# A change to a kernel

A Trainium2 kernel in raw Bass. Each change is traced through the code before it is run; then its result is given, and at the end why.

## The inputs

From the reference program:

~~~python
kernel_name = 'mk_gnn_ffn_d1_gnn_r32_8a2679'
~~~

The reference program's inputs, by name, type and shape:

~~~text
x: float32 [3125, 256]
src: int32 [53125]
dst: int32 [53125]
L0_gnn_W: float32 [256, 256]
L0_ffn_router_w: float32 [8, 256]
L0_ffn_w1: float32 [8, 256, 256]
L0_ffn_b1: float32 [8, 256]
L0_ffn_w2: float32 [8, 256, 256]
L0_ffn_b2: float32 [8, 256]
~~~

## The kernel

This version passes the check below. Parts that the changes do not touch are left out, as marked.

~~~python
import concourse.bass as bass
from concourse import mybir
from contextlib import ExitStack
F32 = mybir.dt.float32
F16 = mybir.dt.float16
I32 = mybir.dt.int32
U32 = mybir.dt.uint32
ALU = mybir.AluOpType
ACT = mybir.ActivationFunctionType
AXX = mybir.AxisListType.X
P = 128
def gnn_moe(nc, x, src, dst, W, router_w, w1, b1, w2, b2, out):
    N, D = x.shape
    E = src.shape[0]
    NE = router_w.shape[0]
    KD = D // P
    NT = -(-N // P)
# ... lines 18 to 27 left out
    SPT = GPT // SETW
# ... lines 29 to 32 left out
    NS = NT * SPT
    BT = 5
    NB = NT // BT
# ... lines 36 to 46 left out
    MAXR = -(-EP // WIN)
    EPS = 1e-5
    CONSTS = 14
    assert NT % BT == 0 and NB % 2 == 1 and EP >= E and KD == 2 and NT * P == NP
    ctx = ExitStack()
    with ctx:
        def sb(name, shape, dt):
            return ctx.enter_context(nc.sbuf_tensor(name, shape, dt))
        def sem(name):
            return ctx.enter_context(nc.semaphore(name))
        X = sb("X", [P, NT, D], F32)
        identf = sb("identf", [P, P], F32)
        identh = sb("identh", [P, P], F16)
        WT = sb("WT", [P, KD, D], F32)
# ... lines 61 to 65 left out
        emax = sb("emax", [P, 2, 2 * NE], F32)
        etop = sb("etop", [2 * NE, 4], F32)
        eexp = sb("eexp", [2 * NE, 2], I32)
        epow = sb("epow", [2 * NE, 4], I32)
        ediag = sb("ediag", [2 * NE, 4, 2 * NE], F32)
# ... lines 71 to 76 left out
        stats = sb("stats", [P, NT, 6], F32)
        mean = sb("mean", [P, NT], F32)
        rstd = sb("rstd", [P, NT], F32)
        lt1 = sb("lt1", [P, NT], F32)
        lt2 = sb("lt2", [P, NT], F32)
        xn = sb("xn", [P, 5, D], F32)
        xT = sb("xT", [P, 5, KD, P], F32)
        turned = (xT, xn[:].rearrange("p q (k n) -> p q k n", k=KD))
        Wsb = xT[:, 0:KD, :, :].rearrange("p h k n -> p h (k n)")
        rw = xT[0:NE, KD, :, :].rearrange("p k n -> p (k n)")
        b1s = xT[0:NE, KD + 1, :, :].rearrange("p k n -> p (k n)")
# ... lines 88 to 102 left out
        GT = 8
        REG = NP + P
# ... lines 105 to 108 left out
        MUL = BT * NE
# ... lines 110 to 113 left out
        wparts = half(NE * 2 * 2 * KD * D).rearrange("p (e o s w) -> p e o s w", e=NE, o=2, s=2)
        xn2 = half(2 * BT * D * 2).bitcast(F32).rearrange("p (t d) -> p t d", d=D)
# ... lines 116 to 125 left out
        def lay(base, first, end):
            at = [first]
            def piece(rows, shape, dt):
# ... lines 129 to 132 left out
                v = base[0:rows, at[0] // 2:(at[0] + size) // 2]
                at[0] += size
                assert at[0] <= end
# ... lines 136 to 164 left out
        wf = second[:, 0:2 * NE * 2 * KD * D].bitcast(F32).rearrange("p (e o w) -> p e o w", e=NE, o=2)
        wpass = arena[:, 0:2 * NE * 2 * KD * D].bitcast(F32).rearrange("p (e o w) -> p e o w", e=NE, o=2)
        assert NE * 2 * KD * D * 4 <= SECOND
# ... lines 168 to 179 left out
        moe = lay(arena, MOE, 2 * ARENA)
# ... lines 181 to 199 left out
        hot2 = moe(P, [BT, NE], F32)
        picked = moe(P, [BT, NE], F32)
        ranks = moe(P, [BT, NE], F32)
        hots16 = moe(P, [BT, NE], F16)
        carry = moe(P, [NE], F32)
        carry16 = moe(P, [2, NE], F16)
        m12 = moe(P, [4, BT], F32)
# ... lines 207 to 213 stand in the diff
        tsel2 = moe(P, [MT, NE], F32)
        tab = moe(P, [8, MT], F32)
        zrow = moe(P, [ROW // 2], I32)
        badI = moe(P, [MT], I32)
        infos = moe(P, [MT, 2], F32)
        otherI = moe(P, [MT], I32)
        samef = moe(P, [MT], F32)
        idxI = moe(P, [MT], I32)
        b1t = moe(P, [KD, MT], F32)
        spread = moe(P, [4, 2 * NE], F32)
# ... lines 224 to 237 left out
        roundsI = sb("roundsI", [1, 1], I32)
        gbase = sb("gbase", [P, NG], F32)
        keytab = sb("keytab", [P, NT, GROUP], F16)
        iotaf = sb("iotaf", [P, P], F32)
        iotah = sb("iotah", [P, P], F16)
        ones = sb("ones", [2 * NE, P], F32)
        zerosh = sb("zerosh", [P, P], F16)
# ... lines 245 to 250 stand in the diff
        ybuf = nc.dram_tensor("expert_rows", [2 * NP, D], F32, kind="Internal").ap()
        edge_table = nc.dram_tensor("edge_table", [TAB, 1], F32, kind="Internal").ap()
        s_pad = sem("pads_written")
        s_edges = sem("edges_loaded")
        s_x = sem("x_loaded")
        s_w = sem("small_weights_loaded")
        s_b2 = sem("output_biases_loaded")
        s_const = sem("constants_ready")
        s_v = sem("vector_chain")
# ... lines 260 to 278 left out
        s_var = sem("variance_ready")
        s_sum = sem("row_sums_ready")
        s_std = sem("std_ready")
# ... lines 282 to 299 left out
        s_cc = sem("counts_copied")
# ... lines 301 to 303 left out
        s_aa = sem("aggregates_added")
        s_window = sem("window_starts_seen")
        s_round_end = sem("round_done")
        s_vr = sem("vector_chain_in_rounds")
        s_stat = sem("tile_statistics_done")
        s_disp = [sem(f"chunks_dispatched_{u}") for u in range(RB)]
        s_xt = [sem(f"tile_rows_loaded_{u}") for u in range(XR)]
# ... lines 311 to 316 stand in the diff
        s_lg = sem("logits_in_psum")
        s_ex = sem("shifted_logits_ready")
        s_exd = sem("exponentials_ready")
        s_hs = sem("picked_experts_ready")
        s_rk = sem("ranks_in_psum")
        s_pos = sem("row_positions_ready")
        s_xup = sem("residual_rows_added")
        s_xhi = sem("first_row_parts_ready")
        s_xlo = sem("second_row_parts_ready")
# ... lines 326 to 328 left out
        s_erow = sem("largest_expert_weights_in_psum")
        s_epow = sem("powers_of_two_ready")
        s_espread = sem("powers_of_two_in_psum")
# ... lines 332 to 346 left out
        s_planes = [sem(f"expert_rows_loaded_{c}") for c in range(NB)]
# ... lines 348 to 352 left out
        CB = 4
# ... lines 354 to 356 left out
        AGR = NB * NT
# ... lines 358 to 360 left out
        SHIFT = BT + 1
        AFTER_SET = {1: 0, 3: 1, 5: 2, 7: 3}
        XUP = float(1 << 11)
        LAG = 2
        TABS = 13
# ... lines 366 to 369 left out
        EXPO = float(127 + 15 + 126 - (D.bit_length() - 1))
        def expert_values(engine, tensor, g, top):
            return nc.values_load_multi_w_load_instructions(
                tensor[0:1, g * GT:(g + 1) * GT], engines=(engine,), min_val=0, max_val=top,
                skip_runtime_bounds_check_because="the list of tiles is clamped where it is made")[1]
        def half_slot(q):
# ... lines 376 to 385 stand in the diff
            AHEAD = 2
            for q in range(AHEAD):
                rows(0, q)
            with eng.Fori(0, NT // 5 - 1) as i:
                for q in range(5):
                    n = q + AHEAD
# ... lines 392 to 397 left out
        def chunk_at(t):
            return ((t - SHIFT) // BT, (t - SHIFT) % BT) if t >= SHIFT else None
# ... lines 400 to 404 left out
        def _(sp):
# ... lines 406 to 417 left out
            for a in range(0, FULL, 6):
                sp.dma_start(X[:, a:a + 6, :],
                             x[a * P:(a + 6) * P, :].rearrange("(t p) c -> p t c", p=P)).then_inc(s_x, 16)
            cut = TAIL // 16 * 16
            sp.dma_start(X[0:cut, FULL, :], x[FULL * P:FULL * P + cut, :]).then_inc(s_x, 16)
            sp.dma_start(X[cut:TAIL, FULL, :], x[FULL * P + cut:N, :]).then_inc(s_x, 16)
# ... lines 424 to 428 left out
            for o, dram in enumerate((w1, w2)):
                for e in range(NE):
                    sp.dma_start(wpass[:, e, o, :].rearrange("p (k c) -> p k c", k=KD),
                                 dram[e, :, :].rearrange("(k p) c -> p k c", p=P)).then_inc(s_wpass, 16)
            sp.wait_ge(s_rounds, 1)
            R = sp.value_load(roundsI[0:1, 0:1], min_val=1, max_val=MAXR)
            with sp.Fori(0, R) as r:
                for t in range(NT):
                    sp.wait_ge(s_cc, r * NS + (t + 1) * SPT + CB)
# ... lines 438 to 441 left out
            sp.wait_ge(s_cnt, R * NS + CF)
            def load_expert(e):
                for o, dram in enumerate((w1, w2)):
                    sp.dma_start(wf[:, bass.ds(e, 1), o, :].rearrange("p a (k c) -> p (a k) c", k=KD),
# ... lines 446 to 449 left out
            sp.wait_ge(s_tabs, TABS)
# ... lines 451 to 457 left out
            ends = nc.values_load_multi_w_load_instructions(
                tailI[0:1, :], engines=(mybir.EngineType.SP,), min_val=0, max_val=NE * REG,
                skip_runtime_bounds_check_because="an expert has at most as many rows as there are nodes")[1]
# ... lines 461 to 463 left out
            for u in range(RB):
                sp.wait_ge(s_disp[u], 16 * 2 * BT * len(range(u, NB, RB)))
# ... lines 466 to 471 left out
            for g in range(NGR):
                at = expert_values(mybir.EngineType.SP, rowI, g, NE * REG)
                for u in range(GT // 2):
                    load_rows(g * GT + u, at[u])
                for u in range(0, GT, 2):
                    load_notes(sp, g * GT + u, at[u])
                for u in range(GT // 2, GT):
                    load_rows(g * GT + u, at[u])
# ... lines 480 to 483 left out
            for c in range(NB):
                sp.dma_start(yplanes[:, c * BT:(c + 1) * BT, :, :], planes[:, c * BT:(c + 1) * BT, :, :]).then_inc(s_planes[c], 16)
            for c in range(NB):
                sp.wait_ge(s_fin, (c + 1) * BT)
                n = BT if c < NB - 1 else BT - 1
                t = c * BT
                sp.dma_start(out[t * P:(t + n) * P, :].rearrange("(t p) c -> p t c", p=P),
                             X[:, t:t + n, :]).then_inc(s_out, 16)
            sp.dma_start(out[FULL * P:FULL * P + cut, :], X[0:cut, FULL, :]).then_inc(s_out, 16)
            sp.dma_start(out[FULL * P + cut:N, :], X[cut:TAIL, FULL, :]).then_inc(s_out, 16)
            sp.wait_ge(s_out, 16 * (NB + 2))
        @block.gpsimd
        def _(pool):
# ... lines 497 to 500 left out
            pool.memset(X[:, FULL, :], 0.0).then_inc(s_pad, 1)
            pool.sem_inc(s_hadd, HR)
            n = [0]
            def const(ins):
                n[0] += 1
                ins.then_inc(s_const, 1)
# ... lines 507 to 510 left out
            const(pool.memset(identf[:], 0.0))
            pool.wait_ge(s_const, n[0])
            const(pool.affine_select(out=identf[:], in_=identf[:], compare_op=ALU.not_equal, fill=1.0,
                                     base=0, pattern=[[-1, P]], channel_multiplier=1))
            const(pool.memset(ones[:], 1.0))
# ... lines 516 to 523 left out
            const(pool.tensor_copy(identh[:], identf[:]))
# ... lines 525 to 544 left out
            with pool.Fori(0, NT // 5) as i:
                for q in range(5):
                    t = i * 5 + q
                    pool.wait_ge(s_hself, t + 1 + HR)
                    xt = X[:, bass.ds(t, 1), :].rearrange("p o d -> p (o d)")
                    pool.tensor_tensor(xt, xt, hself[:, q, :], ALU.add).then_inc(s_hadd, 1)
            R = pool.value_load(roundsI[0:1, 0:1], min_val=1, max_val=MAXR)
            with pool.Fori(0, R) as r:
# ... lines 553 to 556 left out
            pool.wait_ge(s_wg, R * (16 * NH) + 16 * NH)
            pool.wait_ge(s_aa, R * AGR + AF)
# ... lines 559 to 561 left out
            def table(ins):
                k[0] += 1
                ins.then_inc(s_tabs, 1)
# ... lines 565 to 577 left out
            pool.wait_ge(s_tabs, k[0])
# ... lines 579 to 582 left out
            assert k[0] == TABS
            for c in range(NB):
                pool.wait_ge(s_xhi, (c + 1) * BT)
                pool.wait_ge(s_xlo, (c + 1) * BT)
# ... lines 587 to 593 left out
            for j in range(MT):
# ... lines 595 to 600 left out
                if j == 0:
                    pool.wait_ge(s_xlo, NT)
                if j < NT:
                    pool.tensor_scalar(X[:, j, :], X[:, j, :], xgain[:, j:j + 1], xshift[:, j:j + 1],
                                       ALU.mult, ALU.add).then_inc(s_xup, 1)
        @block.scalar
        def _(act):
            act.sem_inc(s_cc, CB)
# ... lines 609 to 613 left out
            act.activation(WT[:], bank[5][:, :].rearrange("p (k n) -> p k n", k=KD), ACT.Copy).then_inc(s_wTc, 1)
            act.activation(rwT[:], bank[6][:, 0:KD * NE].rearrange("p (k n) -> p k n", k=KD), ACT.Copy).then_inc(s_wTc, 1)
            act.activation(b1T[:], bank[6][:, 64:64 + KD * NE].rearrange("p (k n) -> p k n", k=KD),
                           ACT.Copy).then_inc(s_wTc, 1)
            act.wait_ge(s_x, 16 * (FULL // 6 + 2))
            for t in range(NT):
                act.wait_ge(s_sum, t + 1)
                act.activation(xn[:, t % 5, :], X[:, t, :], ACT.Copy, accum_out=lt1[:, t:t + 1]).then_inc(s_sum, 1)
            act.wait_ge(s_sum, NT + 5)
            act.activation(lt3[:], lt1[:], ACT.Copy, scale=-1.0 / D).then_inc(s_sum, 1)
            act.wait_ge(s_sum, NT + 6)
            for t in range(NT):
                act.wait_ge(s_sum, NT + t + 2)
                act.activation(xn[:, t % 5, :], X[:, t, :], ACT.Square, bias=lt3[:, t:t + 1],
                               accum_out=lt2[:, t:t + 1]).then_inc(s_sum, 1)
            act.wait_ge(s_wpass, 16 * 2 * NE)
            for o in range(2):
                for x in range(NE):
                    act.activation(wpass[:, x, o, :], wpass[:, x, o, :], ACT.Abs,
                                   accum_out=emax[:, 0, o * NE + x:o * NE + x + 1]).then_inc(s_emax, 1)
            act.wait_ge(s_sum, 2 * NT + 6)
            act.activation(lt1[:], lt2[:], ACT.Copy, scale=1.0 / D, bias=EPS).then_inc(s_var, 1)
            act.wait_ge(s_var, 1)
            act.activation(lt2[:], lt1[:], ACT.Sqrt).then_inc(s_std, 1)
            act.wait_ge(s_deg, 1)
            halves = bank[7][0:DL, 0:DH].rearrange("p (t h) -> p t h", h=2)
            for h in range(2):
                act.activation(deg[h * DL:(h + 1) * DL, :], halves[:, :, h], ACT.Sqrt, bias=1.0).then_inc(s_sqrt, 1)
            def copy_rows(i, q):
                act.wait_ge(s_tr, i * 5 + (q + 1 + HR))
                act.activation(xT[:, q, :, :], row_slot(q).rearrange("p (k n) -> p k n", k=KD),
                               ACT.Copy).then_inc(s_xT, 1)
            def copy_features(i, q):
                t = i * 5 + q
                act.wait_ge(s_rs, 1)
                act.wait_ge(s_h, t + 1)
                act.activation(H[:, 0, bass.ds(t, 1), :].rearrange("p o d -> p (o d)"), feat_slot(q),
                               ACT.Copy, scale=rsup[:, bass.ds(t, 1)])
                act.wait_ge(s_rs, 1)
# ... lines 653 to 658 stand in the diff
                    act.wait_ge(s_cnt, r * NS + (t * SPT + g + 1 + CF))
                    act.activation(CNT[:, t % 2, :].rearrange("p (a d) -> p a d", a=NT)[:, :, g * SD:(g + 1) * SD],
                                   bank[g % CB][:, 0:NT * SD].rearrange("p (a d) -> p a d", a=NT),
                                   ACT.Copy).then_inc(s_cc, 1)
            act.wait_ge(s_rounds, 1)
            R = act.value_load(roundsI[0:1, 0:1], min_val=1, max_val=MAXR)
# ... lines 665 to 680 stand in the diff
                for q in range(BT):
                    t = c * BT + q
                    act.activation(rows16[:, c % RB, q, 0:D], xn2[:, t % (2 * BT), :], ACT.Copy,
                                   scale=XUP).then_inc(s_xhi, 1)
            def exponentials(c):
                act.wait_ge(s_ex, c + 1)
                act.activation(probs[:], logits[:], ACT.Exp).then_inc(s_exd, 1)
            def first_parts(c):
                for n in HI[c]:
                    x, o = n // 2, n % 2
                    act.wait_ge(s_es, 1)
# ... lines 692 to 706 stand in the diff
            for u in range(RB):
                act.wait_ge(s_disp[u], 16 * 2 * BT * len(range(u, NB, RB)))
            rows_at = expert_values(mybir.EngineType.Activation, rowI, 0, NE * REG)
            for u in range(1, GT, 2):
                load_notes(act, u, rows_at[u])
            act.wait_ge(s_scal, 1)
            for j in range(MT):
# ... lines 714 to 716 left out
                for f in range(KD):
                    act.activation(hidf[:, j % 2, f * P:(f + 1) * P], bank[j % HB][:, f * P:(f + 1) * P], ACT.Gelu,
                                   bias=b1t[:, f, j:j + 1], scale=tab[:, 0, j:j + 1]).then_inc(s_gelu, 1)
# ... lines 720 to 722 left out
                act.activation(hid[:, j % HB, 0, :], hidf[:, j % 2, :], ACT.Copy,
                               scale=tab[:, 1, j:j + 1]).then_inc(s_hhi, 1)
# ... lines 725 to 731 left out
        def _(dve):
# ... lines 733 to 735 left out
            def link(ins):
                count[0] += 1
                ins.then_inc(s_v, 1)
                dve.wait_ge(s_v, count[0])
# ... lines 740 to 744 left out
            dve.tensor_reduce(chmax[:], eval_[:].rearrange("p (q e) -> p q e", q=EQ), AXX, ALU.max).then_inc(s_val, 1)
            L = EQ * P - 1
            link(dve.tensor_tensor(wide[0:EC, 0:L], fdst[:, 0:L], fdst[:, 1:L + 1], ALU.is_gt))
            link(dve.tensor_reduce(unsorted[:], wide[0:EC, 0:L], AXX, ALU.add))
# ... lines 749 to 755 left out
            for h in range(NH):
                link(dve.tensor_scalar(cmpb[:], bank[1][:, 0:NCH], thr[:, h:h + 1], None, ALU.is_lt))
                last = dve.tensor_reduce(cg[:, h:h + 1], cmpb[:], AXX, ALU.add)
# ... lines 759 to 761 left out
            dve.tensor_reduce(wmax[:, 0:1], Wsb.rearrange("p h c -> p (h c)"), AXX, ALU.max).then_inc(s_wmax, 1)
            dve.tensor_reduce(wmax[:, 1:2], Wsb.rearrange("p h c -> p (h c)"), AXX, ALU.min).then_inc(s_wmax, 1)
            dve.tensor_reduce(bmax[0:NE, 0:1], b1s, AXX, ALU.max)
            link(dve.tensor_reduce(bmax[0:NE, 1:2], b1s, AXX, ALU.min))
# ... lines 766 to 786 left out
            dve.tensor_reduce(wtop[:, 0:1], bank[3][0:1, 0:P], AXX, ALU.max)
            link(dve.tensor_reduce(wtop[:, 1:2], bank[3][0:1, P:2 * P], AXX, ALU.min))
# ... lines 789 to 804 left out
            link(dve.tensor_reduce(ng[:], grow[:], AXX, ALU.add))
# ... lines 806 to 815 left out
            link(dve.tensor_tensor(diff[:, 0:NG - 1], bound[:, 1:NG], bound[:, 0:NG - 1], ALU.subtract))
            o = NH * P
            dve.tensor_reduce(small[:, 0:1], diff[:, 0:NG - 1], AXX, ALU.max)
            link(dve.tensor_tensor(rowm[:, 0:EC - 1], bound[:, o:o + EC - 1], bound[:, o + EC + 1:o + 2 * EC], ALU.is_gt))
            dve.tensor_reduce(small[:, 1:2], rowm[:, 0:EC - 1], AXX, ALU.add)
            link(dve.tensor_reduce(small[:, 2:3], bound[:, o + 2 * EC:o + 3 * EC], AXX, ALU.add))
            link(dve.tensor_tensor(small[:, 3:4], small[:, 1:2], small[:, 2:3], ALU.add))
            link(dve.tensor_scalar(small[:, 4:5], small[:, 3:4], 0.0, float(EP), ALU.is_gt, ALU.mult))
            link(dve.tensor_tensor(small[:, 5:6], small[:, 4:5], small[:, 0:1], ALU.max))
            link(dve.tensor_scalar(kcmp[:], kwin[:], small[:, 5:6], None, ALU.is_lt))
            link(dve.tensor_reduce(small[:, 6:7], kcmp[:], AXX, ALU.add))
            link(dve.tensor_scalar(small[:, 7:8], small[:, 6:7], 1.0, None, ALU.max))
            dve.tensor_copy(roundsI[:], small[:, 7:8]).then_inc(s_rounds, 1)
            source_onehots(DCUT[2], NCH // DB)
# ... lines 830 to 846 stand in the diff
                xt = X[:, bass.ds(t, 1), :].rearrange("p o d -> p (o d)")
                dve.tensor_scalar(xn[:, q, :], xt, mean[:, bass.ds(t, 1)], rstd[:, bass.ds(t, 1)],
                                  ALU.subtract, ALU.mult).then_inc(s_xn, 1)
            def split_features(i, q):
                t = i * 5 + q
                dve.wait_ge(s_hself, t + 1 + HR)
                part = H[:, :, bass.ds(t, 1), :].rearrange("p s o d -> p s (o d)")
                dve.scalar_tensor_tensor(part[:, 1, :], feat_slot(q), rsup[:, bass.ds(t, 1)], part[:, 0, :],
                                         ALU.mult, ALU.subtract).then_inc(s_hc, 1)
            dve.wait_ge(s_var, 1)
            dve.tensor_scalar(mean[:], lt3[:], -1.0, None, ALU.mult)
            layernorm_root(0)
# ... lines 859 to 861 left out
            link(dve.reciprocal(rs[:], deg[:]))
# ... lines 863 to 872 left out
            R = dve.value_load(roundsI[0:1, 0:1], min_val=1, max_val=MAXR)
            KR = 6
            with dve.Fori(0, R) as r:
                def rlink(ins, n):
                    ins.then_inc(s_vr, 1)
# ... lines 878 to 887 left out
                rlink(dve.tensor_tensor(keyf[:], keywI[:], gbase[:], ALU.subtract), 4)
# ... lines 889 to 893 left out
                def onehots(t, s):
                    n = r * NS + t * SPT + (s + 1) * SPS
# ... lines 896 to 904 left out
                def accumulate(ab, c, q):
# ... lines 906 to 908 left out
                    dve.scalar_tensor_tensor(X[:, a, :], half_slot(n), rsdown[:, a:a + 1], X[:, a, :],
# ... lines 910 to 925 left out
                        accumulate(*chunk, 4)
                for t in range(NT, NT + SHIFT):
                    ab, c = chunk_at(t)
                    for q in range(BT):
                        accumulate(ab, c, q)
                    if ab == NB - 1:
# ... lines 932 to 952 stand in the diff
                for q in range(BT):
                    t = c * BT + q
                    dve.wait_ge(s_xhi, t + 1)
                    dve.scalar_tensor_tensor(rows16[:, c % RB, q, D:2 * D], xn2[:, t % (2 * BT), :], XUP,
                                             rows16[:, c % RB, q, 0:D], ALU.mult, ALU.subtract).then_inc(s_xlo, 1)
            def pick(c):
# ... lines 959 to 962 left out
                link(dve.tensor_reduce(m12[:, 0, :], probs[:], AXX, ALU.add))
                link(dve.reciprocal(m12[:, 1, :], m12[:, 0, :]))
                link(dve.tensor_tensor(probs[:], probs[:], wide8(m12[:, 1, :]), ALU.mult))
                link(dve.tensor_reduce(m12[:, 0, :], probs[:], AXX, ALU.max))
                link(dve.tensor_tensor(eq[:], probs[:], wide8(m12[:, 0, :]), ALU.is_equal))
                link(dve.tensor_tensor(eq[:], eq[:], rev8[:], ALU.mult))
                link(dve.tensor_reduce(m12[:, 2, :], eq[:], AXX, ALU.max))
# ... lines 970 to 972 left out
                link(dve.tensor_reduce(m12[:, 1, :], picked[:], AXX, ALU.max))
                link(dve.tensor_tensor(eq[:], picked[:], wide8(m12[:, 1, :]), ALU.is_equal))
                link(dve.tensor_tensor(eq[:], eq[:], rev8[:], ALU.mult))
                link(dve.tensor_reduce(m12[:, 2, :], eq[:], AXX, ALU.max))
                link(dve.tensor_tensor(hot2[:], rev8[:], wide8(m12[:, 2, :]), ALU.is_equal))
                link(dve.tensor_tensor(picked[:], hot1[:], hot2[:], ALU.add))
                if c == NB - 1:
# ... lines 980 to 983 left out
                link(dve.reciprocal(m12[:, 3, :], m12[:, 2, :]))
# ... lines 985 to 987 left out
                link(dve.tensor_reduce(counts[:, 0, :], picked[:].rearrange("p q e -> p e q"), AXX, ALU.add))
                link(dve.tensor_tensor(carry[:], carry[:], counts[:, 0, :], ALU.add))
                dve.tensor_copy(carry16[:, (c + 1) % 2, :], carry[:]).then_inc(s_hs, 1)
            def place(c):
                dve.wait_ge(s_rk, c + 1)
                rk = bank[6][:, c * MUL:(c + 1) * MUL].rearrange("p (q e) -> p q e", e=NE)
                link(dve.tensor_tensor(ranks[:], rk, eoff[:], ALU.add))
                if c == NB - 1:
# ... lines 996 to 998 left out
                with nc.allow_low_precision(reason="sums of one exact integer and zeros"):
                    dve.tensor_reduce(posI[:, c * BT:(c + 1) * BT, 0], eq[:], AXX, ALU.add)
                    dve.tensor_reduce(posI[:, c * BT:(c + 1) * BT, 1], ranks[:], AXX, ALU.add).then_inc(s_pos, 1)
            def second_parts(pieces):
                for n in pieces:
                    x, o = n // 2, n % 2
                    dve.wait_ge(s_ew, 16 * 2 * NE)
                    dve.wait_ge(s_whi, n + 1)
                    dve.scalar_tensor_tensor(wparts[:, x, o, 1, :], wf[:, x, o, :],
                                             spread[:, 0, x + o * NE:x + o * NE + 1], wparts[:, x, o, 0, :],
# ... lines 1009 to 1015 stand in the diff
                link(dve.tensor_scalar(etop[:, 2:4], etop[:, 2:4], -1.0, EXPO1, ALU.mult, ALU.add))
                link(dve.tensor_scalar(etop[:, 0:2], etop[:, 2:4], 253.0, float(1 << 23), ALU.min, ALU.mult))
                link(dve.tensor_scalar(etop[:, 2:4], etop[:, 0:2], -1.0, 254.0 * (1 << 23), ALU.mult, ALU.add))
                link(dve.tensor_copy(epow[:], etop[:]))
                for c in range(4):
                    last = dve.tensor_scalar(ediag[:, c, :], identf[0:2 * NE, 0:2 * NE], epow[:, c:c + 1].bitcast(F32),
                                             None, ALU.mult)
# ... lines 1023 to 1048 stand in the diff
            link(dve.tensor_tensor(tiles[0:1, :], n[0:1, :], eoff[0:1, 0, :], ALU.add))
            dve.tensor_copy(tailI[:], tiles[0:1, :]).then_inc(s_tail, 1)
            dve.wait_ge(s_tail, 1)
            link(dve.tensor_scalar(tiles, n, float(P - 1), None, ALU.add))
            link(dve.tensor_copy(countsI[:], tiles))
            link(dve.tensor_scalar(countsI[:], countsI[:], 7, None, ALU.arith_shift_right))
            link(dve.tensor_copy(tiles, countsI[:]))
# ... lines 1056 to 1060 left out
            link(dve.tensor_reduce(ej, tsel[:], AXX, ALU.add))
            link(dve.tensor_tensor(tsel[:], tsel[:], per_tile(tiles), ALU.mult))
            link(dve.tensor_reduce(first, tsel[:], AXX, ALU.add))
            link(dve.tensor_tensor(first, jtab[:], first, ALU.subtract))
# ... lines 1065 to 1071 left out
            def select(out, val):
                link(dve.tensor_tensor(tsel2[:], tsel[:], per_tile(val), ALU.mult))
                link(dve.tensor_reduce(out, tsel2[:], AXX, ALU.add))
            link(dve.tensor_tensor(tsel[:], elist[:], per_expert(ej), ALU.is_equal))
            select(first, n)
            link(dve.tensor_tensor(cnt, first, cnt, ALU.subtract))
# ... lines 1078 to 1081 left out
            select(hu, spread[:, 1, 0:NE])
# ... lines 1083 to 1087 left out
            def read_notes(g):
                at = slice(g * GT, (g + 1) * GT)
                dve.wait_ge(s_inf[g], 16 * GT)
                link(dve.tensor_tensor(samef[:, at], infos[:, at, 1], ej[:, at], ALU.is_equal))
                link(dve.tensor_scalar(otherI[:, at], samef[:, at], -1.0, 1.0, ALU.mult, ALU.add))
                link(dve.tensor_tensor(idxI[:, at], infos[:, at, 0].bitcast(I32), otherI[:, at], ALU.add))
                dve.tensor_tensor(idxI[:, at], idxI[:, at], badI[:, at], ALU.bitwise_or).then_inc(s_idx2, 1)
            def second_hidden(j):
                dve.wait_ge(s_hhi, j + 1)
                dve.scalar_tensor_tensor(hid[:, j % HB, 1, :], hidf[:, j % 2, :], tab[:, 1, j:j + 1],
                                         hid[:, j % HB, 0, :], ALU.mult, ALU.subtract).then_inc(s_hlo, 1)
# ... lines 1099 to 1116 left out
            for c in range(NB):
                dve.wait_ge(s_planes[c], 16)
                for q in range(BT):
                    t = c * BT + q
                    dve.wait_ge(s_xup, t + 1)
                    link(dve.scalar_tensor_tensor(X[:, t, :], yplanes[:, t, 0, :], cw[:, t, 0:1], X[:, t, :],
                                                  ALU.mult, ALU.add))
                    dve.scalar_tensor_tensor(X[:, t, :], yplanes[:, t, 1, :], cw[:, t, 1:2], X[:, t, :],
                                             ALU.mult, ALU.add).then_inc(s_fin, 1)
        @block.tensor
        def _(pe):
            mm = pe.matmul
# ... lines 1129 to 1133 left out
            for q in range(EQ):
                last = mm(bank[0][0:1, q * EC:(q + 1) * EC], chmax[:, q:q + 1], identf[0:EC, 0:EC], start=True, stop=True)
            last.then_inc(s_row, 1)
            for q in range(EQ):
                last = pe.transpose(bank[2][:, q * EC:(q + 1) * EC], fsrc[:, q * P:(q + 1) * P], identf[0:EC, 0:EC])
            last.then_inc(s_srcT, 1)
            pe.wait_ge(s_mrow, 1)
            mm(bank[1][:, 0:NCH], ones[0:1, :], rowp[:], start=True, stop=True).then_inc(s_mb, 1)
            pe.wait_ge(s_w, 48)
            for k in range(KD):
                for h in range(KD):
                    pe.transpose(bank[5][:, k * D + h * P:k * D + (h + 1) * P], Wsb[:, h, k * P:(k + 1) * P], identf[:])
            for k in range(KD):
                pe.transpose(bank[6][:, k * NE:(k + 1) * NE], rw[:, k * P:(k + 1) * P], identf[0:NE, 0:NE])
                last = pe.transpose(bank[6][:, 64 + k * NE:64 + (k + 1) * NE], b1s[:, k * P:(k + 1) * P], identf[0:NE, 0:NE])
            last.then_inc(s_wT, 1)
            pe.wait_ge(s_wmax, 2)
            for m in range(2):
                last = mm(bank[3][0:1, m * P:(m + 1) * P], wmax[:, m:m + 1], identf[:], start=True, stop=True)
            last.then_inc(s_wrow, 1)
            mm(bank[7][0:DL, 0:DH], zerosh[:, 0:DL], zerosh[:, 0:DH], start=True, stop=False)
            def degrees(first, end):
                for b in range(first, end):
                    pe.wait_ge(s_hots, b + 1)
                    for c in range(DB):
                        last = mm(bank[7][0:DL, 0:DH], srclows[:, b % DR, c, :], srchighs[:, b % DR, c, :],
# ... lines 1160 to 1163 left out
            mm(bank[4][:, 0:2], ones[0:1, :], wpow[:].bitcast(F32), start=True, stop=True).then_inc(s_wb, 1)
            degrees(DCUT[0], DCUT[1])
            pe.wait_ge(s_start, 1)
            for h in range(NH):
                last = mm(bank[h // 4][0:1, h % 4 * P:(h % 4 + 1) * P], start[:, h:h + 1], identf[:], start=True, stop=True)
            for n, col in enumerate((fdst[:, EQ * P - 1:EQ * P], fdst[:, 0:1], unsorted[:])):
                last = mm(bank[2][0:1, n * EC:(n + 1) * EC], col, identf[0:EC, 0:EC], start=True, stop=True)
            last.then_inc(s_strow, 1)
            degrees(DCUT[1], NCH // DB)
            mm(bank[7][0:DL, 0:DH], zerosh[:, 0:DL], zerosh[:, 0:DH], start=False, stop=True).then_inc(s_deg, 1)
            def transpose_rows(base, i, q):
                pe.wait_ge(s_xn, base * NT + i * 5 + (q + 1))
                for k in range(KD):
                    last = pe.transpose(row_slot(q)[:, k * P:(k + 1) * P], xn[:, q, k * P:(k + 1) * P], identf[:])
# ... lines 1178 to 1181 left out
            def features(i, q):
                pe.wait_ge(s_xT, i * 5 + (q + 1))
                for k in range(KD):
                    last = mm(feat_slot(q), xT[:, q, k, :], WT[:, k, :], start=(k == 0), stop=(k == KD - 1))
# ... lines 1186 to 1190 left out
            def aggregate(r, ab, c, q):
                n = ab * NT + c * BT + q
                pe.wait_ge(s_aa, r * AGR + (n + 1))
                for j in range(BT):
                    d = ab * BT + j
                    for s in range(2):
                        last = mm(half_slot(n), AT[:, d % (2 * BT), c * BT + q, :], H[:, s, d, :],
# ... lines 1198 to 1203 left out
            def step(r, t):
                chunk = chunk_at(t)
                if t < NT:
                    for g in range(SPT):
# ... lines 1208 to 1210 left out
                        pe.wait_ge(s_cc, r * NS + n)
                        for w in range(SETW):
                            last = mm(bank[g % CB][:, 0:NT * SD].rearrange("p (a d) -> p a d", a=NT)[:, :, w * GROUP:(w + 1) * GROUP],
# ... lines 1214 to 1218 left out
                            if chunk[1] == 0 and q == 0:
                                block_ready(r, chunk[0])
                            aggregate(r, *chunk, q)
                    if chunk:
                        aggregate(r, *chunk, BT - 1)
                else:
                    if chunk[1] == 0:
# ... lines 1226 to 1231 stand in the diff
                pe.wait_ge(s_wg, r * (16 * NH) + 16 * NH)
                pe.wait_ge(s_cc, r * NS + CB)
                for h in range(NH):
                    n = min(P, NG - h * P)
                    last = pe.transpose(bank[2 + h // 4][:, h % 4 * P:h % 4 * P + n], wrows[0:n, h, :], identf[0:n, 0:n])
# ... lines 1237 to 1260 stand in the diff
                base = bank[6][:, c * MUL:(c + 1) * MUL]
                flat = hots16[:].rearrange("p q e -> p (q e)")
                mm(base, tri[:], flat, start=True, stop=False)
                for d in range(1, BT):
                    mm(base[:, d * NE:MUL], ones16[:], flat[:, 0:MUL - d * NE], start=False, stop=False)
# ... lines 1266 to 1282 stand in the diff
            mm(bank[7][:, 256:256 + NE], ones16[:], carry16[:, NB % 2, :], start=True, stop=True).then_inc(s_ct, 1)
            PARTS = ((0, 0), (0, 1), (1, 0))
            pe.wait_ge(s_list, 1)
            pe.wait_ge(s_wlo, 2 * NE)
            expert = {}
            def hidden(j):
                if j % GT == 0:
# ... lines 1290 to 1294 left out
                for f in range(KD):
                    for k in range(KD):
                        for a, (sw, sx) in enumerate(PARTS):
                            last = mm(bank[j % HB][:, f * P:(f + 1) * P],
                                      wparts[:, bass.ds(expert[j], 1), 0, sw, k * D + f * P:k * D + (f + 1) * P].rearrange("p e w -> p (e w)"),
                                      xts[:, j % XR, sx * KD + k, :],
                                      start=(k == 0 and a == 0), stop=(k == KD - 1 and a == 2))
                last.then_inc(s_hid, 1)
            def outputs(j):
# ... lines 1304 to 1306 left out
                for k in range(KD):
                    for a, (sh, sw) in enumerate(PARTS):
                        last = mm(bank[3 + j % 4][:, 0:D], hid[:, j % HB, sh, k * P:(k + 1) * P],
                                  wparts[:, bass.ds(expert[j], 1), 1, sw, k * D:(k + 1) * D].rearrange("p e w -> p (e w)"),
                                  start=(k == 0 and a == 0), stop=(k == KD - 1 and a == 2))
# ... lines 1312 to 1334 left out
~~~

## The check

Each version is built for the chip and then run in the instruction-level simulator with its race detector on. The run must end, and the outputs must be finite and agree with the reference within bounds. A version can fail by a data race, a semaphore race, a deadlock, NaN or inf, wrong values, a read of memory that it has not written, or a refusal by the build. The simulator fills memory that was never written with NaN and refuses most reads of bytes that still belong to an earlier tile.

## Change 1, to the kernel above

~~~diff
--- before.py
+++ after.py
@@ -207,7 +207,6 @@
         posI = moe(P, [NT, 2], I32)
         cw = moe(P, [NT, 2], F32)
         xgain = moe(P, [NT], F32)
-        xshift = moe(P, [NT], F32)
         counts = moe(P, [4, NE], F32)
         countsI = moe(P, [NE], I32)
         tsel = moe(P, [MT, NE], F32)
@@ -245,6 +244,7 @@
         rwT = sb("rwT", [P, KD, NE], F32)
         b1T = sb("b1T", [P, KD, NE], F32)
         lt3 = sb("lt3", [P, NT], F32)
+        xshift = sb("xshift", [P, NT], F32)
         done = sb("done", [1, 1], F32)
         bank = [ctx.enter_context(nc.psum_tensor(f"bank{i}", [P, 512], F32)) for i in range(8)]
         xs = nc.dram_tensor("dispatched_rows", [NE * REG + P, ROW // 2], I32, kind="Internal").ap()
@@ -311,6 +311,15 @@
         s_inf = [sem(f"tile_notes_loaded_{g}") for g in range(NGR)]
         s_ret = [sem(f"expert_rows_returned_{u}") for u in range(YR)]
         s_tabs = sem("expert_tables_ready")
+        s_norm = sem("row_shifts_ready")
+        s_evar = sem("early_variances_ready")
+        s_estd = sem("early_std_ready")
+        s_enorm = sem("early_row_shifts_ready")
+        s_en = sem("early_normalised_rows_ready")
+        s_etr = sem("early_row_transposes_in_psum")
+        s_exT = sem("early_row_transposes_copied")
+        s_elg = sem("early_logits_in_psum")
+        s_ev = sem("early_vector_chain")
         s_n2 = sem("second_normalised_rows_ready")
         s_tr2 = sem("second_row_transposes_in_psum")
         s_xT2 = sem("second_row_transposes_copied")
@@ -376,10 +385,13 @@
             return bank[4 + q % 4][:, 0:D]
         def row_slot(q):
             return bank[q][:, 0:D]
-        def turn_slot(c, q):
-            return bank[q][:, c % 2 * D:(c % 2 + 1) * D]
+        POWB = 5
+        EB = 2
+        EARLY = EB * BT
+        def turn_slot(t):
+            return bank[t % 2 if t < EARLY else (0, 1, 4)[(t - EARLY) % 3]][:, 0:D]
         def logit_slot(c):
-            return bank[7 - 2 * (c % 2)][:, c * MUL:(c + 1) * MUL]
+            return bank[(2, 3, 7, 5, 7)[c]][:, c * MUL:(c + 1) * MUL]
         def feat_slot(q):
             return bank[q][:, D:2 * D]
         def feature_loop(eng, rows, features):
@@ -653,6 +665,23 @@
                 act.wait_ge(s_hadd, t + 1)
                 act.activation(hself[:, q, :], feat_slot(q), ACT.Copy, scale=rs2[:, bass.ds(t, 1)]).then_inc(s_hself, 1)
             feature_loop(act, copy_rows, copy_features)
+            def normalise_rows(t, ready):
+                act.activation(xn2[:, t % (2 * BT), :], X[:, t, :], ACT.Identity, bias=xshift[:, t:t + 1],
+                               scale=rstd[:, t:t + 1]).then_inc(ready, 1)
+            def copy_turned_rows(t, ready):
+                act.activation(turned[t // BT % 2][:, t % BT, :, :], turn_slot(t).rearrange("p (k n) -> p k n", k=KD),
+                               ACT.Copy).then_inc(ready, 1)
+            def early_chunk(r, c):
+                at = slice(c * BT, (c + 1) * BT)
+                act.wait_ge(s_evar, r * EB + (c + 1))
+                act.activation(lt2[:, at], lt1[:, at], ACT.Sqrt).then_inc(s_estd, 1)
+                act.wait_ge(s_enorm, r * EB + (c + 1))
+                for t in range(c * BT, (c + 1) * BT):
+                    normalise_rows(t, s_en)
+            def early_copies(r, c):
+                for t in range(c * BT, (c + 1) * BT):
+                    act.wait_ge(s_etr, r * EARLY + (t + 1))
+                    copy_turned_rows(t, s_exT)
             def copy_counts(r, t):
                 act.wait_ge(s_at[t % 2], r * (16 * PER[t % 2]) + transposed(t))
                 for g in range(SPT):
@@ -665,16 +694,30 @@
             with act.Fori(0, R) as r:
                 for t in range(NT):
                     copy_counts(r, t)
-            act.wait_ge(s_var, 2)
-            act.activation(lt2[:], lt1[:], ACT.Sqrt).then_inc(s_std, 1)
+                early_chunk(r, 0)
+                early_chunk(r, 1)
+                early_copies(r, 0)
+                early_copies(r, 1)
+            act.wait_ge(s_tabs, TABS)
+            act.wait_ge(s_en, R * EARLY)
+            def late_root():
+                act.wait_ge(s_var, 2)
+                act.activation(lt2[:, EARLY:NT], lt1[:, EARLY:NT], ACT.Sqrt).then_inc(s_std, 1)
+                act.wait_ge(s_norm, 1)
+            def normalise_chunk(c):
+                for q in range(BT):
+                    t = c * BT + q
+                    if t - 2 * BT >= EARLY:
+                        act.wait_ge(s_tr2, t - 2 * BT - EARLY + 1)
+                    act.wait_ge(s_xlo, t - 2 * BT + 1)
+                    normalise_rows(t, s_n2)
             def copy_turned(c):
                 for q in range(BT):
                     t = c * BT + q
-                    act.wait_ge(s_tr2, t + 1)
-                    if c >= 2:
-                        act.wait_ge(s_lg, c - 1)
-                    act.activation(turned[c % 2][:, q, :, :], turn_slot(c, q).rearrange("p (k n) -> p k n", k=KD),
-                                   ACT.Copy).then_inc(s_xT2, 1)
+                    act.wait_ge(s_tr2, t - EARLY + 1)
+                    if c - 2 >= EB:
+                        act.wait_ge(s_lg, c - 1 - EB)
+                    copy_turned_rows(t, s_xT2)
             def first_rows(c):
                 if c >= RB:
                     act.wait_ge(s_disp[c % RB], 16 * 2 * BT * (c // RB))
@@ -692,15 +735,18 @@
                     act.wait_ge(s_ew, 16 * 2 * NE)
                     act.activation(wparts[:, x, o, 0, :], wf[:, x, o, :], ACT.Copy,
                                    scale=spread[:, 0, x + o * NE:x + o * NE + 1]).then_inc(s_whi, 1)
-            copy_turned(0)
             first_rows(0)
-            copy_turned(1)
             for c in range(NB):
                 exponentials(c)
+                if c + 1 < NB:
+                    if c + 1 >= EB:
+                        act.wait_ge(s_n2, (c + 2 - EB) * BT)
+                    first_rows(c + 1)
+                if c == 0:
+                    late_root()
                 if c + 2 < NB:
+                    normalise_chunk(c + 2)
                     copy_turned(c + 2)
-                if c + 1 < NB:
-                    first_rows(c + 1)
                 first_parts(c)
             act.wait_ge(s_list, 1)
             act.wait_ge(s_zero, 16 * ZEROS)
@@ -830,17 +876,35 @@
             def layernorm_root(base):
                 dve.wait_ge(s_std, base + 1)
                 link(dve.reciprocal(rstd[:], lt2[:]))
-            def layernorm_second(R):
+            def variances(at, chain):
+                me, mo, ve, vo = (stats[:, at, c] for c in (1, 4, 2, 5))
+                dve.tensor_tensor(lt1[:, at], me, mo, ALU.add)
+                chain(dve.tensor_tensor(lt2[:, at], me, mo, ALU.subtract))
+                dve.tensor_scalar(mean[:, at], lt1[:, at], 0.5, None, ALU.mult)
+                dve.tensor_tensor(rstd[:, at], ve, vo, ALU.add)
+                chain(dve.scalar_tensor_tensor(lt3[:, at], lt2[:, at], 0.25, lt2[:, at], ALU.mult, ALU.mult))
+                chain(dve.scalar_tensor_tensor(lt2[:, at], rstd[:, at], 1.0 / D, lt3[:, at], ALU.mult, ALU.add))
+                return dve.tensor_scalar(lt1[:, at], lt2[:, at], EPS, None, ALU.add)
+            def early_statistics(r, c):
+                links = [0]
+                def chain(ins):
+                    links[0] += 1
+                    ins.then_inc(s_ev, 1)
+                    dve.wait_ge(s_ev, r * (EB * 4) + (c * 4 + links[0]))
+                at = slice(c * BT, (c + 1) * BT)
+                dve.wait_ge(s_stat, r * NT + (c + 1) * BT)
+                variances(at, chain).then_inc(s_evar, 1)
+                dve.wait_ge(s_estd, r * EB + (c + 1))
+                chain(dve.reciprocal(rstd[:, at], lt2[:, at]))
+                dve.scalar_tensor_tensor(xshift[:, at], mean[:, at], -1.0, rstd[:, at], ALU.mult, ALU.mult).then_inc(s_enorm, 1)
+            def late_statistics(R):
+                at = slice(EARLY, NT)
                 dve.wait_ge(s_stat, R * NT)
-                me, mo, ve, vo = (stats[:, :, c] for c in (1, 4, 2, 5))
-                dve.tensor_tensor(lt1[:], me, mo, ALU.add)
-                link(dve.tensor_tensor(lt2[:], me, mo, ALU.subtract))
-                dve.tensor_scalar(mean[:], lt1[:], 0.5, None, ALU.mult)
-                dve.tensor_tensor(rstd[:], ve, vo, ALU.add)
-                link(dve.scalar_tensor_tensor(lt3[:], lt2[:], 0.25, lt2[:], ALU.mult, ALU.mult))
-                link(dve.scalar_tensor_tensor(lt2[:], rstd[:], 1.0 / D, lt3[:], ALU.mult, ALU.add))
-                dve.tensor_scalar(lt1[:], lt2[:], EPS, None, ALU.add).then_inc(s_var, 1)
-                layernorm_root(1)
+                variances(at, link).then_inc(s_var, 1)
+                dve.wait_ge(s_std, 2)
+                link(dve.reciprocal(rstd[:, at], lt2[:, at]))
+                dve.scalar_tensor_tensor(xshift[:, at], mean[:, at], -1.0, rstd[:, at], ALU.mult, ALU.mult).then_inc(s_norm, 1)
+                dve.tensor_scalar(xgain[:], rstd[:], 1.0, None, ALU.add)
             def normalise(base, i, q):
                 t = i * 5 + q
                 dve.wait_ge(s_tr, base * NT + t + 1)
@@ -932,21 +996,17 @@
                         dve.wait_ge(s_aa, r * AGR + (ab * NT + (c + 1) * BT + AF))
                         for q in range(BT):
                             dve.bn_stats(stats[:, c * BT + q, :], X[:, c * BT + q, :]).then_inc(s_stat, 1)
+                        if c < EB:
+                            early_statistics(r, c)
             dve.wait_ge(s_round_end, 1)
-            layernorm_second(R)
             dve.wait_ge(s_tabs, TABS)
             wide8 = lambda a: a.unsqueeze(2).to_broadcast([P, BT, NE])
-            def normalise_chunk(c):
-                for q in range(BT):
-                    t = c * BT + q
-                    if c >= 2:
-                        dve.wait_ge(s_tr2, t - 2 * BT + 1)
-                        dve.wait_ge(s_xhi, t - 2 * BT + 1)
-                    dve.tensor_scalar(xn2[:, t % (2 * BT), :], X[:, t, :], mean[:, t:t + 1], rstd[:, t:t + 1],
-                                      ALU.subtract, ALU.mult).then_inc(s_n2, 1)
             def shift_logits(c):
                 lg = logit_slot(c).rearrange("p (q e) -> p q e", e=NE)
-                dve.wait_ge(s_lg, c + 1)
+                if c < EB:
+                    dve.wait_ge(s_elg, R * EB)
+                else:
+                    dve.wait_ge(s_lg, c + 1 - EB)
                 link(dve.tensor_reduce(m12[:, 0, :], lg, AXX, ALU.max))
                 dve.tensor_tensor(logits[:], lg, wide8(m12[:, 0, :]), ALU.subtract).then_inc(s_ex, 1)
             def second_rows(c):
@@ -1009,7 +1069,7 @@
                                              ALU.mult, ALU.subtract).then_inc(s_wlo, 1)
             def weight_powers():
                 dve.wait_ge(s_erow, 1)
-                link(dve.tensor_reduce(etop[:, 0:1], bank[6][0:2 * NE, 0:P], AXX, ALU.max))
+                link(dve.tensor_reduce(etop[:, 0:1], bank[POWB][0:2 * NE, 0:P], AXX, ALU.max))
                 link(dve.scalar_tensor_tensor(etop[:, 1:2], etop[:, 0:1], float(D), bmax[:, 0:1], ALU.mult, ALU.add))
                 link(dve.tensor_scalar(eexp[:], etop[:, 0:2].bitcast(I32), 23, None, ALU.arith_shift_right))
                 link(dve.tensor_copy(etop[:, 2:4], eexp[:]))
@@ -1023,26 +1083,21 @@
                 last.then_inc(s_epow, 1)
             def spread_powers():
                 dve.wait_ge(s_espread, 1)
-                link(dve.tensor_copy(spread[:], bank[6][:, 256:256 + 4 * 2 * NE].rearrange("p (c e) -> p c e", c=4)))
+                link(dve.tensor_copy(spread[:], bank[POWB][:, 256:256 + 4 * 2 * NE].rearrange("p (c e) -> p c e", c=4)))
                 dve.tensor_tensor(ydown[:], spread[:, 3, 0:NE], spread[:, 2, NE:2 * NE], ALU.mult)
                 dve.tensor_scalar(gdown[:], spread[:, 2, 0:NE], 1.0 / XUP, None, ALU.mult).then_inc(s_es, 1)
             link(dve.tensor_scalar(live[:], lane[:], float(TAIL), None, ALU.is_lt))
             link(dve.tensor_scalar(dead[:], live[:], -1.0e6, 1.0e6, ALU.mult, ALU.add))
-            normalise_chunk(0)
-            dve.tensor_scalar(xgain[:], rstd[:], 1.0, None, ALU.add)
-            link(dve.scalar_tensor_tensor(xshift[:], mean[:], -1.0, rstd[:], ALU.mult, ALU.mult))
-            normalise_chunk(1)
-            weight_powers()
             for c in range(NB):
                 shift_logits(c)
                 second_rows(c)
-                if c == 0:
-                    spread_powers()
                 pick(c)
                 second_parts(LO[c])
                 place(c)
-                if c + 2 < NB:
-                    normalise_chunk(c + 2)
+                if c == 0:
+                    late_statistics(R)
+                    weight_powers()
+                    spread_powers()
             dve.wait_ge(s_ct, 1)
             n, tiles, ends = (counts[:, i, :] for i in range(3))
             link(dve.tensor_copy(n, bank[7][:, 256:256 + NE]))
@@ -1226,6 +1281,27 @@
                         block_ready(r, chunk[0])
                     for q in range(BT):
                         aggregate(r, *chunk, q)
+            def turn_tile(t, ready):
+                for k in range(KD):
+                    last = pe.transpose(turn_slot(t)[:, k * P:(k + 1) * P], xn2[:, t % (2 * BT), k * P:(k + 1) * P], identf[:])
+                last.then_inc(ready, 1)
+            def route_tile(t):
+                c, q = t // BT, t % BT
+                for k in range(KD):
+                    last = mm(logit_slot(c)[:, q * NE:(q + 1) * NE], turned[c % 2][:, q, k, :], rwT[:, k, :],
+                              start=(k == 0), stop=(k == KD - 1))
+                return last
+            def early_turn(r, c):
+                for t in range(c * BT, (c + 1) * BT):
+                    pe.wait_ge(s_en, r * EARLY + (t + 1))
+                    if t >= 2:
+                        pe.wait_ge(s_exT, r * EARLY + (t - 1))
+                    turn_tile(t, s_etr)
+            def early_route(r, c):
+                for t in range(c * BT, (c + 1) * BT):
+                    pe.wait_ge(s_exT, r * EARLY + (t + 1))
+                    last = route_tile(t)
+                last.then_inc(s_elg, 1)
             pe.wait_ge(s_hc, NT + HR)
             R = pe.value_load(roundsI[0:1, 0:1], min_val=1, max_val=MAXR)
             with pe.Fori(0, R) as r:
@@ -1237,24 +1313,25 @@
                 last.then_inc(s_wt, 1)
                 for t in range(NT + SHIFT):
                     step(r, t)
+                    if t == NT + SHIFT - 3:
+                        pe.wait_ge(s_cc, r * NS + (NS + CB))
+                        early_turn(r, 0)
+                    if t == NT + SHIFT - 2:
+                        early_route(r, 0)
+                        early_turn(r, 1)
+                early_route(r, 1)
             pe.wait_ge(s_round_end, 1)
             pe.wait_ge(s_tabs, TABS)
             def turn_rows(c):
-                for q in range(BT):
-                    t = c * BT + q
-                    pe.wait_ge(s_n2, t + 1)
-                    if c:
-                        pe.wait_ge(s_xT2, t - BT + 1)
-                    for k in range(KD):
-                        last = pe.transpose(turn_slot(c, q)[:, k * P:(k + 1) * P], xn2[:, t % (2 * BT), k * P:(k + 1) * P], identf[:])
-                    last.then_inc(s_tr2, 1)
+                for t in range(c * BT, (c + 1) * BT):
+                    pe.wait_ge(s_n2, t - EARLY + 1)
+                    if t - EARLY >= 3:
+                        pe.wait_ge(s_xT2, t - EARLY - 2)
+                    turn_tile(t, s_tr2)
             def route(c):
-                for q in range(BT):
-                    t = c * BT + q
-                    pe.wait_ge(s_xT2, t + 1)
-                    for k in range(KD):
-                        last = mm(logit_slot(c)[:, q * NE:(q + 1) * NE], turned[c % 2][:, q, k, :], rwT[:, k, :],
-                                  start=(k == 0), stop=(k == KD - 1))
+                for t in range(c * BT, (c + 1) * BT):
+                    pe.wait_ge(s_xT2, t - EARLY + 1)
+                    last = route_tile(t)
                 last.then_inc(s_lg, 1)
             def rank(c):
                 pe.wait_ge(s_hs, 2 * c + 1)
@@ -1266,17 +1343,15 @@
                 mm(base.rearrange("p (q e) -> p q e", e=NE), ones16[:],
                    carry16[:, c % 2, :].unsqueeze(1).to_broadcast([P, BT, NE]), start=False, stop=True).then_inc(s_rk, 1)
             pe.wait_ge(s_emax, 2 * NE)
-            mm(bank[6][0:2 * NE, 0:P], emax[:, 0, :], identf[:], start=True, stop=True).then_inc(s_erow, 1)
-            turn_rows(0)
-            route(0)
-            turn_rows(1)
-            pe.wait_ge(s_epow, 1)
-            mm(bank[6][:, 256:256 + 8 * NE], ones[:], ediag[:].rearrange("p c e -> p (c e)"),
-               start=True, stop=True).then_inc(s_espread, 1)
+            mm(bank[POWB][0:2 * NE, 0:P], emax[:, 0, :], identf[:], start=True, stop=True).then_inc(s_erow, 1)
             for c in range(NB):
-                if c + 1 < NB:
+                if c + 1 < NB and c + 1 >= EB:
                     route(c + 1)
                 rank(c)
+                if c == 0:
+                    pe.wait_ge(s_epow, 1)
+                    mm(bank[POWB][:, 256:256 + 8 * NE], ones[:], ediag[:].rearrange("p c e -> p (c e)"),
+                       start=True, stop=True).then_inc(s_espread, 1)
                 if c + 2 < NB:
                     turn_rows(c + 2)
             pe.wait_ge(s_hs, 2 * NB)
~~~

### Trace

1. Diff, in order.
   - `xshift` leaves the `moe` layout for its own `sb` tensor, [P, NT] F32.
   - Nine semaphores are added.
   - `turn_slot(t)` uses banks 0/1 for early tiles and 0/1/4 for late ones. `logit_slot` uses banks 2,3,7,5,7. `POWB` = 5.
   - ACT gains `early_chunk` and `early_copies` at the end of each round, `late_root`, and normalisation through Identity. Its tail is reordered.
   - DVE gains `variances`, `early_statistics` and `late_statistics`. `weight_powers` and `spread_powers` move after `place(0)`.
   - PE gains `early_turn` and `early_route` in the last steps of a round. Its tail skips early chunks, and the power matmuls move to bank 5.

2. Sizes. The five entries of `logit_slot` fit NB = 5, so NT = 25, EARLY = 10 and SHIFT = 6. `chunk_at(t)` gives (3,4) at t=25, then (4,0) to (4,4) at t=26..30. `early_statistics(r,0)` follows chunk (4,0), and `(r,1)` follows (4,1). PE enters `early_turn(0)` after t=28 and `early_route(0)`, `early_turn(1)` after t=29.

3. Can the round deadlock? DVE blocks on `s_estd` after (4,0). ACT supplies it after all `copy_counts`. Those need count matmuls, all issued at t<NT, and the SP transfers, neither of which needs DVE at t>=26. ACT then does chunk 0, and chunk 1 needs DVE's (4,1), which follows PE step 27. Only then does ACT reach `early_copies`, while PE enters `early_turn(0)` after step 28. PE step 28 needs DVE past (4,1), and DVE needs only ACT's second root, which precedes the copies. No cycle.

4. Round counts. `variances` chains three times and the reciprocal once, so 4 per chunk and 8 per round: `r*(EB*4)+c*4+links` runs 1..4, 5..8, then 9.. in r=1. `s_evar`, `s_estd`, `s_enorm` and `s_elg` rise by 2 per round, `s_en`, `s_etr` and `s_exT` by 10. `s_stat` at r*25+5 and +10 matches the `bn_stats` order. Every dependent read in `variances` follows a chained wait, including `mean` reading `lt1` and `lt2` reading `rstd`.

5. Banks in the round. Banks 0..3 hold counts. PE waits `s_cc` >= r*NS+NS+4; with 4 pre-added that means every copy of the round has finished. Tile 2 reuses bank 0 after `s_exT` >= r*10+1, which is tile 0. Tile 9 waits for 8 copies, tile 7's included. `early_route(1)` waits for copy 10, so the next round's counts cannot meet an ACT read. Half slots are `bank[4 + q % 4]`, disjoint. Each logits group of two matmuls closes before the next `start`, so clearing bits, which the Trainium skill's PSUM page says leaves data, harms nothing. The last round's logits stay in banks 2 and 3.

6. Is `xn2` free during a round? It comes from `half`, and the base of that allocator and the place of `AT` and `H` are left out. Printed lines only show that `wparts` precedes it. In block 4 the live `AT` indices are d%10 = 0..4, and indices 5..9 are finished by then. Whether `xn2` lies over live bytes cannot be settled. For the next round, transfers follow `s_cc` increments that ACT makes after `early_copies`, hence after all PE reads of `xn2`. `xshift` was taken out of `moe`; the other early buffers `stats`, `mean`, `rstd`, `lt1`, `lt2`, `lt3`, `xn` and `xT` are separate `sb` tensors.

7. X across rounds: ACT reads tiles 0..9 before `s_en`. PE waits on that before the next round's aggregates, which DVE must see before it accumulates. This closes.

8. Late ACT waits. It waits `s_tabs` = 13, and Pool makes tables only after `s_aa` >= R*AGR+AF, so aggregates are finished before `rows16` is written. `first_rows(0)` and `first_rows(1)` are covered by `s_en` >= R*10; `first_rows(2)` waits `s_n2` >= 5, tile 14. Tile 10 overwrites slot 0 after `s_xlo` >= 1, and its transpose was seen by `s_etr`. Tile 20 waits `s_tr2` >= 1, tile 10, and `s_xlo` >= 11. Both right.

9. `turned` reuse. `copy_turned(2)` and `(3)` omit the `s_lg` wait, but `s_tr2` comes from PE transposes issued after the early routes, and the Trainium skill's TensorE page states that matmuls complete in program order. `copy_turned(4)` waits `s_lg` >= 1, which is `route(2)`. `shift_logits(2)` waits the same value.

10. Does moving `spread_powers` behind `second_parts(LO[0])` hang? ACT's `first_parts` waits `s_es` before each of its pieces. A nonempty `LO[0]` would wait on `s_whi` for ever. `LO` is defined in left-out lines. In the old order ACT reached `first_parts(0)` only after `copy_turned(2)`, which needed DVE's `normalise_chunk(2)` at the end of iteration 0, past `second_parts(LO[0])`. A nonempty `LO[0]` would already have hung, so it is empty. The same chain puts `LO[1]` inside `HI[0]`.

11. Tail, iteration 0. DVE: logits 0, rows, pick, place, `late_statistics`, waiting on `late_root`, which follows `exponentials(0)` and `first_rows(1)`. PE: `rank(0)`, waits `s_epow`, spread matmul, `turn_rows(2)`. ACT: `normalise_chunk(2)`, copies, `first_parts(0)` with `s_es` already reachable. Iteration 1: `normalise_chunk(3)` needs `s_xlo` 6..10 from `second_rows(1)`, which needs only iteration 0's `first_rows(1)`. `copy_turned(3)` needs `turn_rows(3)` after `rank(1)`, which needs `pick(1)` and so `exponentials(1)`, already issued. No cycle.

12. Tail banks. Turn tile 13 reuses bank 0 after `s_xT2` >= 1, tile 10. Bank 5: `erow` is read before `s_epow`, and the spread read precedes `second_rows(1)`, whose `s_xlo` feeds tile 15 and hence `route(3)`. Bank 7: `route(4)` follows `rank(2)`, which waited for `pick(2)`, after the read of logits 2. Bank 6 is left to ranks, and `rank(c+1)` waits for `pick(c+1)`, after `place(c)`.

13. Values. Identity gives x*rstd − mean*rstd in fp32, equal to the old form up to rounding. `xgain` reads all of `rstd` after the reciprocal's link. Pool reads `xgain` and `xshift` after `s_xlo` >= NT, well after both. The [P,1] scale and bias are legal for ACTIVATE. 100 more bytes of SBUF per partition is small; the total cannot be formed.

14. Weighing. No printed order fails. The riskiest access is ACT's write of `xn2` while block 4 is aggregated; its alias is hidden. The riskiest waits are those around `s_es`, closed by step 10. The forecast is a pass, with the hidden layout as the main doubt.

Verdict before the run: it passes the check (chance of passing: 76 in 100).

### Result

The version passed the check. It also gave the right result on a Trainium2 chip.

## Why change 1 passed

A near version failed with a data race:

~~~text
PsumBankConflict: PSUM bank conflict (core 0): DVE READ(bank0) and the earlier PE WRITE(bank0) both use PSUM bank 0, partitions 0-31, and nothing orders them: the earlier instruction is PE instruction #2655 and engine DVE is only synchronized with PE instructions through #2653.
Prior Instruction I-10728 :  PE Matmult out=[dt.float32@bank0_set+128:[[512, 128], [1, 128]]] in=[dt.float32@identf_set:[[128, 128], [1, 128]], dt.float32@arena_set+8320:[[28800, 128], [1, 128]]] start_tensor_calc=True stop_tensor_calc=True is_transpose=True tile_size=(128, 128) tile_position=(0, 0)  update:S[second_row_transposes_in_psum]++1
[cut]
~~~

From that version to this one:

~~~diff
--- before.py
+++ after.py
@@ -386,5 +386,5 @@
         def row_slot(q):
             return bank[q][:, 0:D]
-        POWB = 0
+        POWB = 5
         EB = 2
         EARLY = EB * BT
~~~

The power-of-two matmuls share PSUM with routing, and this is the easiest place to break. After `rank(0)`, PE issues the spread matmul and then `turn_rows(2)`. Its first wait, `s_n2` >= 1, rests on `s_norm`, which DVE raises in `late_statistics` before `weight_powers` and `spread_powers`. So nothing holds tile 10's transposes behind DVE's spread copy.

`turn_slot(10)` is bank 0. With `POWB = 0`, the copy reads the bank those transposes write. The message fits. DVE is synchronized through PE #2653, likely the spread matmul behind `s_espread`. #2655 updates `second_row_transposes_in_psum` at bank 0 +128, likely tile 10's k = 1 transpose. The message does not name the DVE instruction.

`POWB = 5` separates them. After the power matmuls, bank 5 is next written by `route(3)`. That waits for tile 15's copy, hence its normalisation, hence `s_xlo` >= 6 from `second_rows(1)`, which DVE issues after the linked spread copy. The earlier `erow` read is closed by `s_epow`.

The deciding rule is in the message and in the skill's PSUM page: two engines must be ordered per bank and 32-partition quadrant, by the page even at disjoint columns.

The trace in hindsight. Step 12 decided it: it follows bank 5 from the spread read through `second_rows(1)` and tile 15 to `route(3)`. Recounted: tile 15 waits `s_xlo` >= 6, tile 13 waits `s_xT2` >= 1, `s_ev` rises 8 per round, and tile 20 waits `s_xlo` >= 11. Step 12 does not say that bank 0 would have been unordered, and step 14 ranks the `xn2` alias and the `s_es` waits as riskiest instead. Step 6 rests on left-out layout lines; the pass and the correct chip result speak for that layout on the tested input. Step 3's "PE step 28 needs DVE past (4,1)" rests on the left-out value of `AF`. Step 10's deduction about `LO[0]` from the old order holds.

To carry over. When transposes are given new PSUM banks and a scratch matmul's read is moved later on its engine, find the next PE write to the scratch bank and check that some wait chain puts it after that read, whatever columns are used.
